# A change to a kernel

A Trainium2 kernel in raw Bass. Each change is traced through the code before it is run; then its result is given, and at the end why.

## The inputs

The reference program's inputs, by name, type and shape:

~~~text
L0_attn_x: float32 [8, 512, 128]
L0_attn_wavelengths: float32 [128]
L0_attn_phase_bias: float32 [128]
L0_attn_Wq: float32 [128, 128]
L0_attn_bq: float32 [128]
L0_attn_Wk: float32 [128, 128]
L0_attn_bk: float32 [128]
L0_attn_Wv: float32 [128, 128]
L0_attn_bv: float32 [128]
L0_attn_Wo: float32 [128, 128]
L0_attn_bo: float32 [128]
L0_ffn_gate_w: float32 [8, 128]
L0_ffn_expert_w: float32 [8, 128, 128]
L1_attn_W_in: float32 [128, 512]
L1_attn_K_conv: float32 [4, 1, 256]
L1_attn_b_conv: float32 [256]
L1_attn_W_x: float32 [128, 96]
L1_attn_W_dt: float32 [64, 256]
L1_attn_b_dt: float32 [256]
L1_attn_A_log: float32 [256, 16]
L1_attn_D: float32 [256]
L1_attn_W_out: float32 [256, 128]
L1_attn_b_out: float32 [128]
L1_ffn_sim_matrix: float32 [128, 16]
L1_ffn_gates: float32 [16]
L1_ffn_q_proj: float32 [16, 128, 64]
L1_ffn_k_proj: float32 [16, 128, 64]
L1_ffn_v_proj: float32 [16, 128, 64]
L1_ffn_o_proj: float32 [16, 64, 128]
~~~

## The kernel

This version passes the check below. Parts that the changes do not touch are left out, as marked.

~~~python
from contextlib import ExitStack
import math
import numpy as np
import concourse.bass as bass
from concourse import mybir
F32 = mybir.dt.float32
BF16 = mybir.dt.bfloat16
ALU = mybir.AluOpType
ACT = mybir.ActivationFunctionType
AX = mybir.AxisListType.X
P = 128
NB = 8
L = 512
NT = L // P
E1 = 8
E2 = 16
HD = 64
NS = 16
DI = 256
NH = DI // P
DR = 64
W3 = 96
# ... lines 23 to 30 left out
def seen(count):
    return count + HEAD
PAIRS = E2 // 2
UNIT = E2 + PAIRS
AHEAD = 2
def experts_at(r, b):
    base = 2 * NB * E1 + r * NB * UNIT
    return base + (b * UNIT - PAIRS if b else 0)
# ... lines 39 to 55 left out
    for steps, start, at in gens:
# ... lines 57 to 62 left out
FFN = NB * E1
HALF = GROUP * E1
FFN_CLOCK = range(-HALF, FFN + 4)
def ffn_clock(front, front_at, *more):
    return [(front(G), HALF * (G - 1), front_at) for G in range(NB // GROUP)] + list(more)
# ... lines 68 to 71 left out
UNITS = NH * NS
ALL = NB * UNITS
ON_POOL = (2, 5, 8, 11, 14)
HRING = 8
# ... lines 76 to 82 stand in the diff
def products(k, pool):
    return sum(on_pool(i) == pool for i in range(k))
def states_on_dve(s):
    return s - states_on_pool(s)
def states_on_pool(s):
    return sum(i % NS in ON_POOL for i in range(s))
def sum_at(k):
# ... lines 90 to 96 stand in the diff
    there = [turn[1:] for turn in TURNS if FRONT_IN[turn[1]] == i]
    BEFORE7.update(zip(there[1:], there))
# ... lines 99 to 106 stand in the diff
def finish(steps):
    for _ in steps:
        pass
def overlapped(front, main):
    finish(front(0, 0))
    for b in range(NB):
        main(b, b % 2, front(b + 1, 1 - b % 2) if b + 1 < NB else iter(()))
# ... lines 114 to 120 left out
def macaron(nc, x, wl, phase, WqT, bq, WkT, bk, Wv, bv, WoT, bo, gateT, expT, W_in, K_conv, b_conv, W_x,
            W_dt, b_dt, A_log, D, W_out, b_out, sim, gates, wqkv, wo2, out):
    with ExitStack() as ctx:
# ... lines 124 to 133 left out
        ident = sb("ident", [P, P])
# ... lines 135 to 157 left out
        win_sb = sb("win_sb", [P, 2 * DI])
        wx_sb = sb("wx_sb", [P, DR + 2 * NS])
        wdt_sb = sb("wdt_sb", [DR + 1, DI])
        wout_sb = sb("wout_sb", [P, NH, P])
# ... lines 162 to 165 left out
        bout3 = sb("bout3", [3, L], BF16)
        ones3 = sb("ones3", [3, L], BF16)
# ... lines 168 to 176 left out
        xn = sb("xn", [P, NT, P])
# ... lines 178 to 192 left out
        whole = [both[:, 2 + i, :] for i in range(2)]
# ... lines 194 to 209 left out
        xpad = sb("xpad", [P, L + 4])
        rstd_s, nmr_s = (sb(n, [P, NB, NT]) for n in ("rstd_s", "nmr_s"))
        th = sb("th", [P, L])
        thr = sb("thr", [P, L])
        u2 = [sb(f"u2{i}", [P, NH, L]) for i in range(2)]
        g2 = [sb(f"g2{i}", [P, NH, L]) for i in range(2)]
        dlt = sb("dlt", [DR + 1, L])
        az = sb("az", [P, L])
        ez = sb("ez", [P, L])
        lz = sb("lz", [P, L])
        dt_ = [sb(f"dt{i}", [P, NH, L]) for i in range(2)]
        du = [sb(f"du{i}", [P, NH, L]) for i in range(2)]
        less = sb("less", [64, 32], BF16)
# ... lines 223 to 225 left out
        yg = both[:, DRING + HRING:16, :]
# ... lines 227 to 231 left out
        bc_dram = nc.dram_tensor("bc_dram", [NB, 2 * NS, L], F32).ap()
        bc_rows = xnT[0][0:2 * NS, :]
        hs = [sb(f"hs{i}", [P, L]) for i in range(HRING - RING)] + xe
        bcT3 = wT3
        Cs = [at2[:], qk_sb[:].rearrange("p j c -> p (j c)")]
        xn_odd = prob[0][:].rearrange("p (j c) -> p j c", j=NT)
        bias_rest, bias_part, bias_own = (t[0:3, 0:P + DI] for t in (az, ez, lz))
        taps = both[:, 8:10, :]
# ... lines 240 to 246 stand in the diff
        w_in = plain("w_in")
        set_pool, set_dve, set_pe, set_act = (plain(n) for n in ("set_pool", "set_dve", "set_pe", "set_act"))
        chain_dve = plain("chain_dve")
# ... lines 250 to 252 left out
        rows_out = plain("rows_out")
# ... lines 254 to 256 left out
        bc_out = plain("bc_out")
# ... lines 258 to 268 left out
        xT_sb = sem("xT_sb")
# ... lines 270 to 274 left out
        wT_sb = sem("wT_sb")
        bc_ps = sem("bc_ps")
        xe_made = sem("xe_made")
        xe_used = sem("xe_used")
        acc_ps = sem("acc_ps")
        acc_used = sem("acc_used")
# ... lines 281 to 284 left out
        qkv_sb, qkT_ps, qkT_sb, sc_ps, nmax_made, prob_made, pT_ps, pT_sb, at_ps, at_sb = (
            sem(n) for n in ("qkv_sb", "qkT_ps", "qkT_sb", "sc_ps", "nmax_made", "prob_made", "pT_ps", "pT_sb", "at_ps", "at_sb"))
        nmr_made, bank7_ps, part_ps, dlt_sb, g_made, th_made, thr_made, u_made, Du_done, ez_made, ln_made, dt_made, gates_made, \
            bcT_sb, C_ps, dA_made, dB_made, h_made, hc_dve, hc_pool, hc_used, yg_made = (
                sem(n) for n in ("nmr_made", "bank7_ps", "part_ps", "dlt_sb", "g_made", "th_made", "thr_made", "u_made", "Du_done", "ez_made",
# ... lines 290 to 311 left out
        def seq(b):
            return xs[:, bass.ds(b * L, L)]
# ... lines 314 to 318 left out
        def _(sp):
            def load_x(b):
                sp.dma_start(xs[:, b * L:(b + 1) * L].rearrange("p (j c) -> p j c", j=NT), xr[b]).then_inc(x_in[b // GROUP], 16)
            for b in range(GROUP):
                load_x(b)
            for dst, src in ffn_loads:
                sp.dma_start(dst, src).then_inc(w_ffn, 16)
            for s in progress:
                sp.sem_inc(s, HEAD)
            for b in range(GROUP, NB):
                load_x(b)
            with nc.allow_non_contiguous_dma(reason="small vectors, one element to a partition"):
                for dst, src in loads:
                    sp.dma_start(dst, src).then_inc(w_in, 16)
            def store(b):
                sp.wait_ge(acc_used, seen(5 * NB + b + 1))
                sp.dma_start(outr[b], xs[:, b * L:(b + 1) * L].rearrange("p (j c) -> p j c", j=NT)).then_inc(stored, 16)
            def rows_to_dram(r, b):
                sp.wait_ge(rows_made, seen(r * NB + b + 1))
                sp.dma_start(w_rows[r * NB + b], rows_sb[b % 2]).then_inc(rows_out, 16)
            def widen(r, m):
                n = r * NB * E2 + m
                c, e = divmod(m, E2)
                if e == 0:
                    sp.wait_ge(rows_out, 16 * (r * NB + c + 1))
                if n >= SLOTS:
                    sp.wait_ge(xe_made, seen(expert_before(r, m)))
                else:
                    sp.wait_ge(xe_made, seen(2 * FFN - GSLOTS + n + 1))
                sp.dma_start(wide[n % SLOTS], w_rows[r * NB + c, e:e + 1, :].to_broadcast([P, L])).then_inc(wide_in[n % SLOTS], 16)
            def bc_to_dram(b):
                sp.wait_ge(dlt_sb, seen(2 * (b + 1)))
                sp.dma_start(bc_dram[b], bc_rows).then_inc(bc_out, 16)
            def widen_B(s):
# ... lines 353 to 358 stand in the diff
            def widen_C(s):
                b, e = divmod(s, NS)
# ... lines 361 to 370 stand in the diff
                    if U % 2 == 0 and 0 <= (U + 6) // 2 < NB * NS and (U + 6) // 2 % NS in ON_POOL:
                        widen_C((U + 6) // 2)
            def ffn(r):
                for n in range(r * FFN, (r + 1) * FFN):
                    b, e = divmod(n, E1)
                    if b % GROUP == 0 and e == 0:
                        sp.wait_ge(gT_sb, seen(b // GROUP + 1))
                        for q in range(GROUP):
                            sp.dma_start(g_dram[b + q].rearrange("e (j t) -> j e t", j=NT), grows[q * NT * E1:(q + 1) * NT * E1, :]).then_inc(g_out, 16)
                    if e == 0:
                        sp.wait_ge(g_out, 16 * (b // GROUP + 1) * GROUP)
                    if n >= GSLOTS:
                        sp.wait_ge(xe_made, seen(n + 1 - GSLOTS))
                    sp.dma_start(gwide[n % GSLOTS], g_dram[b, e:e + 1, :].to_broadcast([P, L])).then_inc(gwide_in[n % GSLOTS], 16)
# ... lines 385 to 399 left out
            sp.wait_ge(stored, 16 * NB)
        @block.gpsimd
        def _(pool):
# ... lines 403 to 445 left out
            def norms(layer):
                for b in range(1 if layer == 3 else 0, NB):
                    rstd_of(layer * NB + b)
                    if layer in (3, 5):
                        invn_of((layer // 4) * NB + b)
                    if layer == 3 and b >= LEAD:
# ... lines 452 to 465 stand in the diff
                        pool.wait_ge(gates_made, seen(NH * b + h + 1))
                    pool.wait_ge(B_in[s % RING], 16 * (s // RING + 1))
                    if k >= DRING:
                        pool.wait_ge(h_made, seen(k + 1 - DRING))
                    pool.tensor_tensor(dB[k % DRING], du[b % 2][:, h, :], Bs[s % RING][:], ALU.mult).then_inc(dB_made, 1)
                def times_C(k):
                    n = states_on_pool(k // NH)
                    pool.wait_ge(C_in[n % 2], 16 * (n // 2 + 1))
                    pool.wait_ge(h_made, seen(k + 1))
# ... lines 475 to 481 stand in the diff
                    for k in (U - 4, U - 3):
                        if 0 <= k < ALL and on_pool(k) and U == k + 3 + k % NH:
                            times_C(k)
                    due(steps, U)
            def scan_weights():
                for k in range(4):
                    pool.tensor_tensor(wcv[:, k, :], win_sb[:, 0:DI], tap_rows[k // 2][:, (k % 2) * DI:(k % 2 + 1) * DI], ALU.mult)
                pool.tensor_tensor(Dmat[:], ident[:].unsqueeze(1).to_broadcast([P, NH, P]), D_sb[:].unsqueeze(2).to_broadcast([P, NH, P]), ALU.mult)
# ... lines 490 to 515 left out
        def _(act):
            act.preload_act_table_set("exp_and_others")
            def xT_copy(g, par, reader=None, count=None, ps=0):
# ... lines 519 to 521 left out
                act.activation(xnT[par][:], bank[ps][:], ACT.Copy).then_inc(xT_sb, 1)
            def ffn(layer, r):
                def front(G):
                    def normed(s):
# ... lines 526 to 528 left out
                        for j in range(NT):
                            k = NT * s + j
                            act.activation((xn_odd if s % 2 else xn)[:, j, :], tile(GROUP * G + s, j), ACT.Identity,
                                           bias=gnmr[:, k:k + 1], scale=grstd[:, k:k + 1]).then_inc(xn_made, 1)
                    def turned(s):
                        b = GROUP * G + s
                        act.wait_ge(xT_ps, seen(layer * NB + b + 1))
                        act.activation(gxT[b], bank[0][:], ACT.Copy).then_inc(xT_sb, 1)
# ... lines 537 to 568 left out
                steps = ffn_clock(front, (6, 7, 8, 9, 10, 11, 17, 21), (prep(), HALF, (4, 10)) if layer == 0 else (routed(3, 0, early=True), HALF, (7, 17, 21, 25)))
                for u in FFN_CLOCK:
                    due(steps, u)
            def attention(layer):
                def front(b, par):
                    xT_copy(layer * NB + b, par, v_ps, b - 1)
                    yield
                    act.wait_ge(s_ps, seen(NT * b))
                    for k in range(4):
                        act.wait_ge(frac_made, seen(4 * b + k + 1))
                        act.activation(feat[:, k, :], frac[:, k, :], ACT.Sin, scale=TURN).then_inc(feat_made, 1)
                    yield
                def main(b, par, ahead):
                    act.wait_ge(acc_ps, seen(b))
                    for k in range(NT):
                        act.wait_ge(s_ps, seen(NT * b + k + 1))
                        act.activation(PT[:, k, :], bank[2 + k % 2][:], ACT.Exp, scale=1.0 / math.sqrt(P)).then_inc(p_made, 1)
# ... lines 586 to 588 left out
            def routed(layer, r, early=False):
                def front(b):
                    n = r * NB + b
                    act.wait_ge(xe_made, seen(experts_at(r, b - 2) + E2 if b > 1 else 0))
                    xT_copy(layer * NB + b, b % 2, ps=1)
                    yield
                    act.wait_ge(ex_in, seen(n + 1))
                    act.activation(ex[:], lg[:], ACT.Exp).then_inc(ex_out, 1)
                    yield
                    act.wait_ge(rows_ps, seen(n + 1))
                    if n > 1:
                        act.wait_ge(rows_out, 16 * (n - 1))
                    act.activation(rows_sb[b % 2], bank[1][0:E2, :], ACT.Copy).then_inc(rows_made, 1)
                    yield
                    act.wait_ge(wT_ps, seen(n + 1))
                    act.wait_ge(bc_ps, seen(PAIRS * max(0, n - 2)))
                    act.activation(wT3[b % 3][:], bank[1][0:W3, 0:L // 2].bitcast(BF16), ACT.Copy).then_inc(wT_sb, 1)
                    yield
                if early:
                    return front(0)
                def back(b):
                    n = r * NB + b
                    act.wait_ge(qkT_ps, seen(n + 1))
                    act.activation(qT[:], bank[0][0:HD, :], ACT.Copy).then_inc(qkT_sb, 1)
                    act.activation(kT[:], bank[0][HD:P, :], ACT.Copy).then_inc(qkT_sb, 1)
                    yield
                    for t in range(NT):
                        w = (t + 1) * P
                        act.wait_ge(nmax_made, seen(NT * n + t + 1))
                        act.wait_ge(pT_ps, seen(NT * n + t - 1))
                        act.activation(prob[t % 2][:, 0:w], bank[6][:, 0:w], ACT.Exp, bias=nmax[:, t:t + 1],
                                       scale=HD ** -0.5, accum_out=dens[:, t:t + 1]).then_inc(prob_made, 1)
                        yield
                        act.wait_ge(pT_ps, seen(NT * n + t + 1))
                        act.wait_ge(at_ps, seen(NT * n + t - 1))
                        act.activation(prT[t % 2][:, 0:w], bank[0][:, 0:w], ACT.Copy).then_inc(pT_sb, 1)
                        yield
                    act.wait_ge(at_ps, seen(NT * (n + 1)))
                    act.activation(at2[:], bank[7][:], ACT.Copy).then_inc(at_sb, 1)
                    yield
                def qkv_copies(b):
                    act.wait_ge(xe_used, seen(experts_at(r, b) + E2))
                    for h in range(2):
                        qkv = bank[4 + h][:, 0:2 * 3 * HD].rearrange("p (j c) -> p j c", j=2)
                        act.activation(qk_sb[:, 2 * h:2 * h + 2, :], qkv[:, :, 0:P], ACT.Copy).then_inc(qkv_sb, 1)
# ... lines 634 to 644 stand in the diff
                    act.wait_ge(xT_ps, seen(g))
                    for j in range(NT):
# ... lines 647 to 674 stand in the diff
                    act.preload_act_table_set("natural_log_exp_and_others")
# ... lines 676 to 682 stand in the diff
                        act.wait_ge(ez_made, seen(n + 2))
                        act.wait_ge(dt_made, seen(NH * b + h))
                        act.activation(lz[:], ez[:], ACT.Ln, bias=1.0).then_inc(ln_made, 1)
                        yield
                    act.preload_act_table_set("exp_and_others")
# ... lines 688 to 695 stand in the diff
                        act.wait_ge(dt_made, seen(NH * b + h + 1))
# ... lines 697 to 703 stand in the diff
                    due(steps, U)
            for layer, work in enumerate((lambda: ffn(0, 0), lambda: attention(1), lambda: ffn(2, 1),
                                          lambda: routed(3, 0), lambda: scan(4), lambda: routed(5, 1))):
# ... lines 707 to 709 left out
        def _(pe):
            def xT(g, ps=0):
                pe.wait_ge(xT_sb, seen(g))
# ... lines 713 to 716 left out
            def logits(g, n, par, w, e):
                pe.wait_ge(xT_sb, seen(g + 1))
                pe.wait_ge(wT_sb, seen(n))
# ... lines 720 to 722 left out
            def ffn(layer, r):
                base = r * FFN
                def front(G):
                    def turned(s):
                        g = layer * NB + GROUP * G + s
                        pe.wait_ge(xT_sb, seen(g))
# ... lines 729 to 732 left out
                    def scored(s):
                        b = GROUP * G + s
                        pe.wait_ge(xT_sb, seen(layer * NB + b + 1))
# ... lines 736 to 787 left out
                steps = ffn_clock(front, (7, 8, 9, 10, 11, 12, 20), (prep(), HALF, (5, 9)) if layer == 0 else (routed(3, 0, early=True), HALF, (6, 8, 20, 23)))
# ... lines 789 to 792 left out
            def attention(layer):
                def front(b, par):
                    g = layer * NB + b
                    xT(g)
                    yield
                    pe.wait_ge(xT_sb, seen(g + 1))
                    for k, w in enumerate((wq_sb, wk_sb)):
                        pe.wait_ge(turn_used, seen(2 * b - 1 + k))
                        pe.matmul(bank[4 + k][:], w[:], xnT[par][:], start=True, stop=True).then_inc(qk_ps, 1)
                    yield
                    pe.wait_ge(v_made, seen(b))
                    for j in range(NT):
                        m = pe.matmul(bank[6][:, j * P:(j + 1) * P], xnT[par][:, j * P:(j + 1) * P], wvo[:], start=True, stop=True)
                    m.then_inc(v_ps, 1)
                    yield
# ... lines 808 to 827 left out
            def routed(layer, r, early=False):
                base = experts_at(r, 0)
                def front(b):
                    n = r * NB + b
                    g = layer * NB + b
                    pe.wait_ge(wT_sb, seen(n))
                    if early:
                        pe.wait_ge(gT_sb, seen(4))
                    xT(g, ps=1)
                    yield
                    logits(g, n, b % 2, simn, E2)
                    yield
                    pe.wait_ge(w3_made, seen(2 * n + 1))
                    for j in range(NT):
                        m = pe.transpose(bank[1][0:E2, j * P:(j + 1) * P], wts[:, j, :], ident[:])
                    m.then_inc(rows_ps, 1)
                    yield
                    pe.wait_ge(w3_made, seen(2 * n + 2))
                    pe.wait_ge(rows_made, seen(n + 1))
                    parts = bank[1][0:W3, 0:L // 2].bitcast(BF16)
                    for j in range(NT):
                        m = pe.transpose(parts[:, j * P:(j + 1) * P], w3[:, j, :], identb[:])
                    m.then_inc(wT_ps, 1)
                    yield
                if early:
                    return front(0)
                def back(b):
# ... lines 855 to 871 left out
                    def attended(t):
                        if t == 0:
                            pe.wait_ge(acc_used, seen(g))
# ... lines 875 to 878 left out
                        m.then_inc(at_ps, 1)
                    pe.wait_ge(qkv_sb, seen(6 * (n + 1)))
# ... lines 881 to 907 left out
                def unit(i, b, e):
                    pe.wait_ge(xe_made, seen(base + i + 1))
                    if e == 0:
                        pe.wait_ge(qkv_sb, seen(6 * (r * NB + b)))
                    for j in range(NT):
# ... lines 913 to 916 left out
                        else:
                            m = pe.matmul(bank[7][:, j * P:(j + 1) * P], x_e, wo2_sb[:, e - E2, :],
                                          start=(e == E2 and j == 0), stop=(e == UNIT - 1 and j == NT - 1))
                    m.then_inc(xe_used, 1)
                def spread(c, k):
                    p = c * PAIRS + k
                    if p > 1:
                        q, m = divmod(p - 2, PAIRS)
# ... lines 925 to 930 stand in the diff
                    if ahead is not None and (u + AHEAD) % UNIT >= E2:
                        spread((u + AHEAD) // UNIT - 1, (u + AHEAD) % UNIT - E2)
# ... lines 933 to 939 stand in the diff
                    last, c = BEFORE7[name, b]
                    h = int(last[-1]) if last[-1] in "01" else 0
                    if last == "xT":
                        pe.wait_ge(xT_sb, seen(layer * NB + c + 1))
                    elif last == "dlt":
                        pe.wait_ge(bcT_sb, seen(3 * (c + 1)))
                    elif last == "out":
                        pe.wait_ge(acc_used, seen(layer * NB + c + 1))
                    else:
                        pe.wait_ge({"conv": u_made, "res": g_made, "z": dt_made}[last[:-1]], seen(NH * c + h + 1))
# ... lines 950 to 964 stand in the diff
                            if tap == 1:
                                yield
# ... lines 967 to 1006 stand in the diff
                        pe.wait_ge(bcT_sb, seen(3 * (s // NS + 1)))
                    if d >= 2:
                        pe.wait_ge(hc_dve, seen(NH * (d - 1)))
                    pe.matmul(C_bank[d % 2][:], pick[:, NS + s % NS, :], bcT3[s // NS % 3][:], start=True, stop=True).then_inc(C_ps, 1)
                def skip_u(b, h):
                    pe.wait_ge(u_made, seen(NH * b + h + 1))
                    if b:
                        pe.wait_ge(yg_made, seen(NH * (b - 1) + h + 1))
                    pe.matmul(bank[4 + h][:], Dmat[:, h, :], u2[b % 2][:, h, :], start=True, stop=False).then_inc(Du_done, 1)
                def sum_of(k):
# ... lines 1017 to 1023 stand in the diff
                            skip_u(U // UNITS, h)
                    for k in range(max(0, U - 8), min(ALL, U)):
                        if sum_at(k) == U:
                            sum_of(k)
                    if 0 <= U + 1 < ALL and U % 2 and not on_pool(U + 1):
                        spread_C((U + 1) // 2)
                    due(steps, U)
            for layer, work in enumerate((lambda: ffn(0, 0), lambda: attention(1), lambda: ffn(2, 1),
                                          lambda: routed(3, 0), lambda: scan(4), lambda: routed(5, 1))):
# ... lines 1033 to 1035 left out
        def _(dve):
# ... lines 1037 to 1046 left out
            dve.tensor_copy(pick2[:].rearrange("k e a c -> k (e a) c"), pick32[:, 0:E2].unsqueeze(2).to_broadcast([W3, E2, HD])).then_inc(set_dve, 1)
            def moments(b, split, done):
# ... lines 1049 to 1060 left out
                dve.tensor_scalar(ve[:], mv[:, :, 1], EPS, None, ALU.add).then_inc(done, 1)
            def norm(g, b, split=False):
# ... lines 1063 to 1066 left out
                for j in range(NT):
                    dve.tensor_scalar(xn[:, j, :], tile(b, j), mv[:, j, 0:1], rstd[:, j:j + 1], ALU.subtract, ALU.mult).then_inc(xn_made, 1)
# ... lines 1069 to 1086 left out
            def ffn(layer, r):
                base = r * FFN
                def front(G):
# ... lines 1090 to 1167 left out
                steps = ffn_clock(front, (0, 1, 2, 3, 4, 6, 13, 14, 15, 16, 19, 20), (prep(), HALF, (1, 2, 7, 13, 19)) if layer == 0 else (routed(3, 0, early=True), HALF, (0, 1, 4, 5, 12, 13, 14, 16, 18, 20)))
# ... lines 1169 to 1180 left out
            def attention(layer):
                def front(b, par):
                    yield from norm(layer * NB + b, b)
                    for k in range(2):
                        dve.wait_ge(qk_ps, seen(2 * b + k + 1))
                        dve.wait_ge(frac_made, seen(4 * b + 2 * k))
                        dve.tensor_scalar(trn[0], bank[4 + k][:], turn[:, 0:1], turn[:, 1 + k:2 + k], ALU.mult, ALU.add).then_inc(turn_used, 1)
                        dve.wait_ge(turn_used, seen(2 * b + k + 1))
                        link(dve.tensor_scalar(trn[1], trn[0], 0.25, None, ALU.add))
                        for c in range(2):
                            link(dve.tensor_scalar(whole[c], trn[1 - c], ROUND, -ROUND, ALU.add, ALU.add))
                            dve.wait_ge(feat_made, seen(4 * b - 3 + 2 * k + c))
                            dve.tensor_tensor(frac[:, 2 * k + c, :], trn[1 - c], whole[c], ALU.subtract).then_inc(frac_made, 1)
                    yield
                    dve.wait_ge(v_ps, seen(b + 1))
                    dve.wait_ge(acc_ps, seen(b))
                    dve.tensor_tensor(vext[:, :, 0:P], bank[6][:].rearrange("p (j c) -> p j c", j=NT),
                                      brow[:].unsqueeze(1).to_broadcast([P, NT, P]), ALU.add).then_inc(v_made, 1)
                    yield
# ... lines 1200 to 1212 left out
            def routed(layer, r, early=False):
                base = experts_at(r, 0)
                def front(b):
# ... lines 1216 to 1250 left out
                def back(b):
                    n = r * NB + b
                    for t in range(NT):
                        dve.wait_ge(sc_ps, seen(NT * n + t + 1))
                        link(dve.tensor_reduce(smax[:, t:t + 1], bank[6][:, 0:(t + 1) * P], AX, ALU.max))
                        dve.tensor_scalar(nmax[:, t:t + 1], smax[:, t:t + 1], -HD ** -0.5, None, ALU.mult).then_inc(nmax_made, 1)
                        yield
                    dve.wait_ge(at_sb, seen(n + 1))
                    link(dve.tensor_scalar(rden[:], dens[:], 2.0, None, ALU.mult))
                    link(dve.reciprocal(rden[:], rden[:]))
                    yield
                    dve.wait_ge(xe_used, seen(pairs_at(r, b) + PAIRS))
                    for j in range(NT):
                        m = dve.scalar_tensor_tensor(tile(b, j), bank[7][:, j * P:(j + 1) * P], rden[:, j:j + 1], tile(b, j), ALU.mult, ALU.add)
                    m.then_inc(acc_used, 1)
                    yield
                    if layer == 3:
                        dve.wait_ge(acc_used, seen(layer * NB + b + 1))
                        yield from moments(b, True, sc_var)
                        yield
                        dve.wait_ge(sc_rstd, seen(b + 1))
                        dve.scalar_tensor_tensor(nmr_s[:, b, :], mv[:, :, 0], -1.0, rstd_s[:, b, :], ALU.mult, ALU.mult).then_inc(nmr_made, 1)
# ... lines 1273 to 1278 stand in the diff
                        b, e = divmod(u, UNIT)
                        if e == 0:
                            dve.wait_ge(xT_sb, seen(layer * NB + b + 1))
# ... lines 1282 to 1287 left out
                            w = wide[m % SLOTS]
                        else:
                            dve.wait_ge(bc_ps, seen(r * NB * PAIRS + (b - 1) * PAIRS + e - E2 + 1))
# ... lines 1291 to 1315 stand in the diff
                    for h in range(NH):
                        dve.wait_ge(hc_used, seen(sums_of(b, h)))
                        if b:
                            dve.wait_ge(acc_ps, seen(NB + b))
# ... lines 1320 to 1327 stand in the diff
                    dve.wait_ge(C_ps, seen(d + 1))
                    if k >= HRING:
                        dve.wait_ge(hc_used, seen(SUM_RANK[k - HRING]))
                    dve.tensor_tensor(hc[k % HRING], hs[k % HRING][:], C_bank[d % 2][:], ALU.mult).then_inc(hc_dve, 1)
                def scan_of(k):
                    dve.wait_ge(dA_made, seen(k + 1))
                    dve.wait_ge(dB_made, seen(k + 1))
                    if k >= HRING:
# ... lines 1336 to 1342 stand in the diff
                    if 0 <= U - 1 < ALL and not on_pool(U - 1):
                        times_C(U - 1)
                    due(steps, U)
            for layer, work in enumerate((lambda: ffn(0, 0), lambda: attention(1), lambda: ffn(2, 1),
                                          lambda: routed(3, 0), lambda: scan(4), lambda: routed(5, 1))):
                work()
                layer_end(dve, layer)
def kernel(**inputs):
# ... lines 1351 to 1369 left out
    for name, v in laid.items():
        v = _np.ascontiguousarray(v)
        arrays[f"in_{name}_dram"] = v
        args.append(nc.dram_tensor(f"in_{name}_dram", v.shape, _mybir.dt.from_np(v.dtype), kind="ExternalInput").ap())
    args.append(nc.dram_tensor("out_0_dram", (8, 512, 128), _mybir.dt.float32, kind="ExternalOutput").ap())
# ... lines 1375 to 1377 left out
~~~

## The check

Each version is built for the chip and then run in the instruction-level simulator with its race detector on. The run must end, and the outputs must be finite and agree with the reference within bounds. A version can fail by a data race, a semaphore race, a deadlock, NaN or inf, wrong values, a read of memory that it has not written, or a refusal by the build. The simulator fills memory that was never written with NaN and refuses most reads of bytes that still belong to an earlier tile.

## Change 1, to the kernel above

~~~diff
--- before.py
+++ after.py
@@ -76,7 +76,9 @@
 DRING = 6
 FRONT7 = {"xT": -11, "dlt": -8, "conv0": -7, "conv1": 2, "z0": 9, "z1": 12, "res0": 15, "res1": 17}
 OUT7 = 7
+SECOND7 = {"xT": -2, "dlt": 1, "conv0": 2, "conv1": 8, "z0": 12, "z1": 14, "res0": 16, "res1": 18}
 FRONT_IN = {"xT": 7, "dlt": 7, "conv0": 2, "conv1": 2, "z0": 2, "z1": 7, "res0": 2, "res1": 7, "out": 7}
+FIRST_IN = {7: 1, 2: 4}
 SCAN_CLOCK = range(-UNITS - 16, ALL + 12)
 def on_pool(k):
     return k % UNITS // NH in ON_POOL
@@ -90,7 +92,7 @@
     return max(k + (6 if on_pool(k) else 3), k // UNITS * UNITS + 7)
 SUM_ORDER = sorted(range(ALL), key=lambda k: (sum_at(k), k))
 SUM_RANK = {k: i + 1 for i, k in enumerate(SUM_ORDER)}
-TURNS = sorted([(UNITS * (b - 1) + at, name, b) for b in range(NB) for name, at in FRONT7.items()]
+TURNS = sorted([(UNITS * (b - 1) + at, name, b) for b in range(NB) for name, at in (SECOND7 if b == 1 else FRONT7).items()]
                + [(UNITS * (b + 1) + OUT7, "out", b) for b in range(NB)])
 BEFORE7 = {}
 for i in (2, 7):
@@ -99,8 +101,9 @@
 IN7 = {turn[1:]: i + 1 for i, turn in enumerate(t for t in TURNS if t[1] not in ("xT", "out"))}
 def sums_of(b, h):
     return max(SUM_RANK[b * UNITS + NH * s + h] for s in range(NS))
-def on_clock(front, front_at, back=None, back_at=()):
-    return ([(back(b), UNITS * (b + 1), back_at) for b in range(NB)] if back else []) + [(front(b), UNITS * (b - 1), front_at) for b in range(NB)]
+def on_clock(front, front_at, second_at, back=None, back_at=()):
+    return ([(back(b), UNITS * (b + 1), back_at) for b in range(NB)] if back else []) + [
+        (front(b), UNITS * (b - 1), second_at if b == 1 else front_at) for b in range(1, NB)]
 def step(steps, slot, at):
     if slot in at:
         next(steps, None)
@@ -240,7 +243,8 @@
         tap_rows = [hs[0], hs[1]]
         bank = [ctx.enter_context(nc.psum_tensor(f"bank{i}", [P, L], F32)) for i in range(8)]
         decay = [bank[0], bank[6]]
-        front_bank = {name: bank[i] for name, i in FRONT_IN.items()}
+        def front_bank(name, b):
+            return bank[FRONT_IN[name] if b else FIRST_IN[FRONT_IN[name]]]
         C_bank = [bank[3], bank[1]]
         x_in = [plain(f"x_in{i}") for i in range(2)]
         w_ffn = plain("w_ffn")
@@ -353,6 +357,8 @@
                 b, e = divmod(s, NS)
                 if e == 0:
                     sp.wait_ge(bc_out, 16 * (b + 1))
+                if s == 0:
+                    sp.wait_ge(at_ps, seen(NT * NB))
                 if s >= RING:
                     sp.wait_ge(dB_made, seen(NH * (s + 1 - RING)))
                 sp.dma_start(Bs[s % RING][:], bc_dram[b, e:e + 1, :].to_broadcast([P, L])).then_inc(B_in[s % RING], 16)
@@ -361,10 +367,13 @@
                 n = states_on_pool(s)
                 if n >= 2:
                     sp.wait_ge(hc_pool, seen(NH * (n - 1)))
+                else:
+                    sp.wait_ge(xe_made, seen(2 * FFN + NB * UNIT))
                 sp.dma_start(Cs[n % 2], bc_dram[b, NS + e:NS + e + 1, :].to_broadcast([P, L])).then_inc(C_in[n % 2], 16)
             def scan():
+                bc_to_dram(0)
                 for U in SCAN_CLOCK:
-                    if (U + 4) % UNITS == 0 and 0 <= (U + 4) // UNITS + 1 < NB:
+                    if (U - 5 if U < UNITS - 5 else U + 4) % UNITS == 0 and 0 <= (U + 4) // UNITS + 1 < NB:
                         bc_to_dram((U + 4) // UNITS + 1)
                     if U % 2 and 0 <= (U + 9) // 2 < NB * NS:
                         widen_B((U + 9) // 2)
@@ -452,14 +461,18 @@
                         scan_rstd(b - LEAD)
                 if layer == 3:
                     for b in range(NB - LEAD, NB):
+                        if b == NB - 1:
+                            finish(scan(4, early=True))
                         scan_rstd(b)
-            def scan(layer):
+            def scan(layer, early=False):
                 def front(b):
                     for h in range(NH):
                         pool.wait_ge(dt_made, seen(NH * b + h + 1))
                         pool.wait_ge(u_made, seen(NH * b + h + 1))
                         pool.tensor_tensor(du[b % 2][:, h, :], dt_[b % 2][:, h, :], u2[b % 2][:, h, :], ALU.mult).then_inc(gates_made, 1)
                         yield
+                if early:
+                    return front(0)
                 def dB_of(k):
                     b, s, h = k // UNITS, k // NH, k % NH
                     if k % UNITS < NH:
@@ -475,7 +488,7 @@
                     if k >= HRING:
                         pool.wait_ge(hc_used, seen(SUM_RANK[k - HRING]))
                     pool.tensor_tensor(hc[k % HRING], hs[k % HRING][:], Cs[n % 2], ALU.mult).then_inc(hc_pool, 1)
-                steps = on_clock(front, (15, 18))
+                steps = on_clock(front, (15, 18), (17, 19))
                 for U in SCAN_CLOCK:
                     if 0 <= U + 3 < ALL:
                         dB_of(U + 3)
@@ -634,11 +647,13 @@
                         for d in range(2):
                             act.activation(v2[:, 2 * h:2 * h + 2, d, :], qkv[:, :, P:3 * HD], ACT.Copy).then_inc(qkv_sb, 1)
                 steps = by_clock(front, 1 if layer == 3 else 0, (6, 14, 17, 19), back, (18, 22, 23, 25, 26, 28, 29, 31, 32, 34))
+                if layer == 3:
+                    steps.append((scan(4, early=True), UNIT * (NB - 1), (10, 14, 20, 21, 24, 27, 30, 33, 34, 35, 36, 38, 41)))
                 for u in CLOCK:
                     if u % UNIT == E2 and 0 <= u < UNIT * NB:
                         qkv_copies(u // UNIT)
                     due(steps, u)
-            def scan(layer):
+            def scan(layer, early=False):
                 def front(b):
                     g, par = layer * NB + b, b % 2
                     act.wait_ge(nmr_made, seen(b + 1))
@@ -647,28 +662,31 @@
                         act.activation(xn[:, j, :], tile(b, j), ACT.Identity, bias=nmr_s[:, b, j:j + 1], scale=rstd_s[:, b, j:j + 1]).then_inc(xn_made, 1)
                     yield
                     act.wait_ge(xT_ps, seen(g + 1))
-                    act.activation(xpad[:, 1:L + 1], front_bank["xT"][:], ACT.Copy).then_inc(xT_sb, 1)
+                    act.activation(xpad[:, 1:L + 1], front_bank("xT", b)[:], ACT.Copy).then_inc(xT_sb, 1)
                     yield
                     def tanh_u(h):
                         act.wait_ge(bank7_ps, seen(IN7[f"conv{h}", b]))
                         act.wait_ge(u_made, seen(NH * b + h))
-                        act.activation(th[:], front_bank[f"conv{h}"][:], ACT.Tanh, scale=0.5).then_inc(th_made, 1)
+                        act.activation(th[:], front_bank(f"conv{h}", b)[:], ACT.Tanh, scale=0.5).then_inc(th_made, 1)
                     if b == 0:
                         act.preload_act_table_set("exp_and_others")
+                        act.wait_ge(xe_made, seen(experts_at(0, NB - 2) + E2))
+                        act.wait_ge(bc_ps, seen(PAIRS * (NB - 1)))
+                        act.wait_ge(rows_out, 16 * NB)
                     act.wait_ge(bank7_ps, seen(IN7["dlt", b]))
                     if b >= 3:
                         act.wait_ge(C_ps, seen(states_on_dve(NS * (b - 2))))
-                    act.activation(bcT3[b % 3][0:32, :], front_bank["dlt"][DR:W3, :], ACT.Copy).then_inc(bcT_sb, 1)
-                    act.activation(dlt[0:DR, :], front_bank["dlt"][0:DR, :], ACT.Copy).then_inc(dlt_sb, 1)
+                    act.activation(bcT3[b % 3][0:32, :], front_bank("dlt", b)[DR:W3, :], ACT.Copy).then_inc(bcT_sb, 1)
+                    act.activation(dlt[0:DR, :], front_bank("dlt", b)[0:DR, :], ACT.Copy).then_inc(dlt_sb, 1)
                     if b:
                         act.wait_ge(bc_out, 16 * b)
-                    act.activation(bc_rows, front_bank["dlt"][DR:W3, :], ACT.Copy).then_inc(dlt_sb, 1)
+                    act.activation(bc_rows, front_bank("dlt", b)[DR:W3, :], ACT.Copy).then_inc(dlt_sb, 1)
                     yield
                     tanh_u(0)
                     yield
                     for part in (1, 2):
                         act.wait_ge(part_ps, seen(2 * b + part))
-                        act.activation(bcT3[b % 3][32 * part:32 * (part + 1), :], front_bank["dlt"][0:32, :], ACT.Copy).then_inc(bcT_sb, 1)
+                        act.activation(bcT3[b % 3][32 * part:32 * (part + 1), :], front_bank("dlt", b)[0:32, :], ACT.Copy).then_inc(bcT_sb, 1)
                         yield
                     tanh_u(1)
                     yield
@@ -676,7 +694,7 @@
                     for h in range(NH):
                         n = 2 * (NH * b + h)
                         act.wait_ge(bank7_ps, seen(IN7[f"z{h}", b]))
-                        act.activation(az[:], front_bank[f"z{h}"][:], ACT.Abs).then_inc(ez_made, 1)
+                        act.activation(az[:], front_bank(f"z{h}", b)[:], ACT.Abs).then_inc(ez_made, 1)
                         act.wait_ge(ez_made, seen(n + 1))
                         act.activation(ez[:], az[:], ACT.Exp, scale=-1.0).then_inc(ez_made, 1)
                         yield
@@ -688,8 +706,10 @@
                     for h in range(NH):
                         act.wait_ge(bank7_ps, seen(IN7[f"res{h}", b]))
                         act.wait_ge(g_made, seen(NH * b + h))
-                        act.activation(thr[:], front_bank[f"res{h}"][:], ACT.Tanh, scale=0.5).then_inc(thr_made, 1)
-                        yield
+                        act.activation(thr[:], front_bank(f"res{h}", b)[:], ACT.Tanh, scale=0.5).then_inc(thr_made, 1)
+                        yield
+                if early:
+                    return front(0)
                 def decay_of(k):
                     b, s, h = k // UNITS, k // NH % NS, k % NH
                     if s == 0:
@@ -697,7 +717,7 @@
                     if k >= len(decay):
                         act.wait_ge(h_made, seen(k + 1 - len(decay)))
                     act.activation(decay[k % len(decay)][:], dt_[b % 2][:, h, :], ACT.Exp, scale=A[:, h, s:s + 1]).then_inc(dA_made, 1)
-                steps = on_clock(front, (-13, -10, -6, -5, -2, 1, 4, 11, 12, 13, 14, 16, 19))
+                steps = on_clock(front, (-13, -10, -6, -5, -2, 1, 4, 11, 12, 13, 14, 16, 19), (-4, -1, 3, 4, 5, 7, 10, 13, 14, 15, 16, 17, 20))
                 for U in SCAN_CLOCK:
                     if 0 <= U + 1 < ALL:
                         decay_of(U + 1)
@@ -925,6 +945,8 @@
                         pe.wait_ge(xe_made, seen(pairs_at(r, q) + m + 1))
                     pe.matmul(bank[2 + p % 2][:], pick2[:, k, :, :].rearrange("p a c -> p (a c)"), wT3[c % 3][:], start=True, stop=True).then_inc(bc_ps, 1)
                 steps = by_clock(front, 1 if layer == 3 else 0, (5, 7, 16, 18), back, (18, 20, 23, 26, 28, 29, 30, 31, 32, 33))
+                if layer == 3:
+                    steps.append((scan(4, early=True), UNIT * (NB - 1), (12, 17, 18, 19, 22, 25, 26, 28, 32, 34, 37, 39)))
                 for u in CLOCK:
                     i = unit_at(u)
                     ahead = unit_at(u + AHEAD)
@@ -933,7 +955,7 @@
                     if i is not None:
                         unit(i, *divmod(u, UNIT))
                     due(steps, u)
-            def scan(layer):
+            def scan(layer, early=False):
                 def into_bank7(name, b):
                     if (name, b) not in BEFORE7:
                         return
@@ -950,15 +972,17 @@
                 def front(b):
                     g, par = layer * NB + b, b % 2
                     into_bank7("xT", b)
+                    if b == 0:
+                        pe.wait_ge(wT_sb, seen(NB))
                     for j in range(NT):
                         pe.wait_ge(xn_made, seen(NT * g + j + 1))
-                        m = pe.transpose(front_bank["xT"][:, j * P:(j + 1) * P], xn[:, j, :], ident[:])
+                        m = pe.transpose(front_bank("xT", b)[:, j * P:(j + 1) * P], xn[:, j, :], ident[:])
                     m.then_inc(xT_ps, 1)
                     yield
                     pe.wait_ge(xT_sb, seen(g + 1))
                     def conv(h):
                         into_bank7(f"conv{h}", b)
-                        to = front_bank[f"conv{h}"][:]
+                        to = front_bank(f"conv{h}", b)[:]
                         pe.matmul(to, bias3[:, P + h * P:P + (h + 1) * P], ones3[:], start=True, stop=False)
                         for tap in range(4):
                             m = pe.matmul(to, wcv[:, tap, h * P:(h + 1) * P], xpad[:, tap:tap + L], start=False, stop=(tap == 3))
@@ -967,40 +991,44 @@
                         m.then_inc(bank7_ps, 1)
                         yield
                     conv0 = conv(0)
+                    if b == 0:
+                        pe.wait_ge(qkv_sb, seen(6 * NB))
                     pe.wait_ge(xT_sb, seen(g + 1))
                     next(conv0)
                     yield
                     into_bank7("dlt", b)
-                    pe.matmul(front_bank["dlt"][0:W3, :], wx_sb[:], xpad[:, 1:L + 1], start=True, stop=True).then_inc(bank7_ps, 1)
+                    pe.matmul(front_bank("dlt", b)[0:W3, :], wx_sb[:], xpad[:, 1:L + 1], start=True, stop=True).then_inc(bank7_ps, 1)
                     yield
                     next(conv0)
                     yield
                     for part in range(2):
                         pe.wait_ge(dlt_sb, seen(2 * (b + 1)))
                         pe.wait_ge(bcT_sb, seen(3 * b + part + 1))
-                        pe.matmul(front_bank["dlt"][0:32, :], ident[0:32, 0:32], bc_rows, start=True, stop=False)
-                        m = pe.matmul(front_bank["dlt"][0:32, :], less[0:32 * (part + 1), :], bcT3[b % 3][0:32 * (part + 1), :], start=False, stop=True)
+                        pe.matmul(front_bank("dlt", b)[0:32, :], ident[0:32, 0:32], bc_rows, start=True, stop=False)
+                        m = pe.matmul(front_bank("dlt", b)[0:32, :], less[0:32 * (part + 1), :], bcT3[b % 3][0:32 * (part + 1), :], start=False, stop=True)
                         m.then_inc(part_ps, 1)
                         yield
                     yield from conv(1)
                     for h in range(NH):
                         into_bank7(f"z{h}", b)
-                        pe.matmul(front_bank[f"z{h}"][:], wdt_sb[:, h * P:(h + 1) * P], dlt[:], start=True, stop=True).then_inc(bank7_ps, 1)
+                        pe.matmul(front_bank(f"z{h}", b)[:], wdt_sb[:, h * P:(h + 1) * P], dlt[:], start=True, stop=True).then_inc(bank7_ps, 1)
                         yield
                     for h in range(NH):
                         into_bank7(f"res{h}", b)
-                        pe.matmul(front_bank[f"res{h}"][:], win_sb[:, DI + h * P:DI + (h + 1) * P], xpad[:, 1:L + 1], start=True, stop=True).then_inc(bank7_ps, 1)
+                        pe.matmul(front_bank(f"res{h}", b)[:], win_sb[:, DI + h * P:DI + (h + 1) * P], xpad[:, 1:L + 1], start=True, stop=True).then_inc(bank7_ps, 1)
                         yield
                 def back(b):
                     into_bank7("out", b)
-                    pe.matmul(front_bank["out"][:], ones3[:, 0:P], bout3[:], start=True, stop=False)
+                    pe.matmul(front_bank("out", b)[:], ones3[:, 0:P], bout3[:], start=True, stop=False)
                     for h in range(NH):
                         pe.wait_ge(yg_made, seen(NH * b + h + 1))
                         for j in range(NT):
-                            m = pe.matmul(front_bank["out"][:, j * P:(j + 1) * P], yg[:, h, j * P:(j + 1) * P], wout_sb[:, h, :],
+                            m = pe.matmul(front_bank("out", b)[:, j * P:(j + 1) * P], yg[:, h, j * P:(j + 1) * P], wout_sb[:, h, :],
                                           start=False, stop=(h == NH - 1 and j == NT - 1))
                     m.then_inc(acc_ps, 1)
                     yield
+                if early:
+                    return front(0)
                 def spread_C(s):
                     d = states_on_dve(s)
                     if s % NS == 0:
@@ -1017,7 +1045,7 @@
                     pool = on_pool(k)
                     pe.wait_ge(hc_pool if pool else hc_dve, seen(products(k + 1, pool)))
                     pe.matmul(bank[4 + k % NH][:], ident[:], hc[k % HRING], start=False, stop=(SUM_RANK[k] == sums_of(k // UNITS, k % NH))).then_inc(hc_used, 1)
-                steps = on_clock(front, (-11, -9, -8, -7, -4, -1, 0, 2, 9, 12, 15, 17), back, (OUT7,))
+                steps = on_clock(front, (-11, -9, -8, -7, -4, -1, 0, 2, 9, 12, 15, 17), (-2, 0, 1, 2, 4, 6, 7, 8, 12, 14, 16, 18), back, (OUT7,))
                 for U in SCAN_CLOCK:
                     for h in range(NH):
                         if 0 <= U < ALL and U % UNITS == 5 + h:
@@ -1273,6 +1301,8 @@
                         yield
                 steps = by_clock(front, 1 if layer == 3 else 0, (0, 1, 3, 4, 10, 11, 12, 13, 15, 16),
                                  back, (22, 25, 28, 31, 37, 50) + ((54, 55, 57) if layer == 3 else ()))
+                if layer == 3:
+                    steps.append((scan(4, early=True), UNIT * (NB - 1), (22, 31, 35, 37, 39, 42)))
                 for u in CLOCK:
                     i = unit_at(u)
                     if i is not None:
@@ -1291,25 +1321,25 @@
                             w = bank[2 + (e - E2) % 2][:]
                         dve.tensor_tensor(xe[i % RING][:], xnT[b % 2][:] if e < E2 else at2[:], w, ALU.mult).then_inc(xe_made, 1)
                     due(steps, u)
-            def scan(layer):
+            def scan(layer, early=False):
                 def front(b):
                     g, par = layer * NB + b, b % 2
                     def u_of(h):
                         dve.wait_ge(th_made, seen(NH * b + h + 1))
                         if b >= 2:
                             dve.wait_ge(Du_done, seen(NH * (b - 2) + h + 1))
-                        dve.scalar_tensor_tensor(u2[par][:, h, :], th[:], 1.0, front_bank[f"conv{h}"][:], ALU.add, ALU.mult).then_inc(u_made, 1)
+                        dve.scalar_tensor_tensor(u2[par][:, h, :], th[:], 1.0, front_bank(f"conv{h}", b)[:], ALU.add, ALU.mult).then_inc(u_made, 1)
                     u_of(0)
                     yield
                     u_of(1)
                     yield
                     for h in range(NH):
                         dve.wait_ge(ln_made, seen(NH * b + h + 1))
-                        dve.scalar_tensor_tensor(dt_[par][:, h, :], front_bank[f"z{h}"][:], 0.0, lz[:], ALU.max, ALU.add).then_inc(dt_made, 1)
+                        dve.scalar_tensor_tensor(dt_[par][:, h, :], front_bank(f"z{h}", b)[:], 0.0, lz[:], ALU.max, ALU.add).then_inc(dt_made, 1)
                         yield
                     for h in range(NH):
                         dve.wait_ge(thr_made, seen(NH * b + h + 1))
-                        dve.scalar_tensor_tensor(g2[par][:, h, :], thr[:], 1.0, front_bank[f"res{h}"][:], ALU.add, ALU.mult).then_inc(g_made, 1)
+                        dve.scalar_tensor_tensor(g2[par][:, h, :], thr[:], 1.0, front_bank(f"res{h}", b)[:], ALU.add, ALU.mult).then_inc(g_made, 1)
                         yield
                 def back(b):
                     par = b % 2
@@ -1320,8 +1350,10 @@
                         dve.scalar_tensor_tensor(yg[:, h, :], bank[4 + h][:], 0.25, g2[par][:, h, :], ALU.mult, ALU.mult).then_inc(yg_made, 1)
                         yield
                     dve.wait_ge(acc_ps, seen(NB + b + 1))
-                    dve.tensor_tensor(seq(b), seq(b), front_bank["out"][:], ALU.add).then_inc(acc_used, 1)
-                    yield
+                    dve.tensor_tensor(seq(b), seq(b), front_bank("out", b)[:], ALU.add).then_inc(acc_used, 1)
+                    yield
+                if early:
+                    return front(0)
                 def times_C(k):
                     dve.wait_ge(h_made, seen(k + 1))
                     d = states_on_dve(k // NH)
@@ -1336,7 +1368,7 @@
                         pool = on_pool(k - HRING)
                         dve.wait_ge(hc_pool if pool else hc_dve, seen(products(k - HRING + 1, pool)))
                     dve.tensor_tensor_scan(hs[k % HRING][:], decay[k % len(decay)][:], dB[k % DRING], 0.0, ALU.mult, ALU.add).then_inc(h_made, 1)
-                steps = on_clock(front, (-3, 6, 13, 16, 18, 20), back, (4, 5, 10))
+                steps = on_clock(front, (-3, 6, 13, 16, 18, 20), (5, 11, 15, 17, 19, 21), back, (4, 5, 10))
                 for U in SCAN_CLOCK:
                     if 0 <= U < ALL:
                         scan_of(U)
~~~

### Trace

1. Hunks in order.
- Constants: `SECOND7` (turn times for b=1) and `FIRST_IN` (bank 7→1, 2→4 for b=0). `TURNS`, and so `BEFORE7` and `IN7`, take the new times.
- `on_clock` takes `second_at`; fronts run for b=1..7 only.
- `front_bank` becomes a function of (name, b).
- SP: `widen_B` waits on `at_ps` at s=0; `widen_C` waits on `xe_made` for its first two states; `scan` opens with `bc_to_dram(0)` and its later condition changes.
- Pool: the early front(0) runs inside `norms(3)`, before `scan_rstd(7)`.
- ACT, PE, DVE: `scan(4, early=True)` is appended to the steps of routed layer 3 at base 24*7=168. New waits go on `xe_made`, `bc_ps`, `rows_out`, `wT_sb` and `qkv_sb`.
- The rest renames `front_bank[...]` and adds second slot lists.

2. Do the slot lists match the yields? PE front has xT, conv0a, dlt, conv0b, two parts, conv1a, conv1b, z0, z1, res0, res1: 12 steps against 12 slots in both lists. For b=1 they fall at -2, 0, 1, 2, 4, 6, 7, 8, 12, 14, 16, 18. `bank7_ps` rises at dlt 1, conv0 2, conv1 8, z0 12, z1 14, res0 16, res1 18, exactly `SECOND7`. `IN7` agrees with the issue order.

3. Bank 1 for b=0. The routed front uses it for xT, logits, rows and wT. PE runs `pe.wait_ge(wT_sb, seen(NB))` before the transpose, and ACT's wT copy of n=7 is the eighth increment, so the last routed reader is done. Afterwards `C_bank[1]` is bank 1, first written by `spread_C(1)` at U=1 (d=1, no `hc_dve` wait). Could it meet DVE's read of res1? At U=-2, `into_bank7("xT", 1)` has predecessor ("res1", 0) and waits `g_made` for 2; DVE increments that after its read, which itself follows `thr_made`. Bank 1 is free by then.

4. Bank 4 for b=0. Routed qkv lives in banks 4 and 5, and conv0 is preceded by `pe.wait_ge(qkv_sb, seen(6 * NB))`. Those copies are issued at u=184; PE's wait is at u=185. `skip_u(0,0)` at U=5 writes bank 4 later; the same `g_made` 2 wait precedes it on PE. This holds.

5. `bcT3[0]` is `wT3[0]`, last used for c=6. ACT waits `bc_ps` for 8*7=56, which covers c=0..6. `bc_rows` is `xnT[0]`, last used by b=6; `xe_made` to `experts_at(0, 6) + E2` covers DVE's reads, and the b=6 logits precede the b=7 transpose on PE, whose count ACT has passed. `xn` is rewritten only after `xT_ps` 32, so layer 3's last transpose has read it.

6. Could Pool block the routed layer? `finish(scan(4, early=True))` waits `dt_made` 2, made by DVE at u=168+37. DVE first needs `sc_rstd` 8 at about slot 57 of back(7). `scan_rstd(6)` precedes `finish`. On the printed lines no cycle appears; `by_clock` and `CLOCK` are left out.

7. `Cs`: at2 and qk_sb. `widen_C` waits `xe_made` 128+192=320, all routed products. The last pairs read at2, which follows `at_sb` and so PE's reads of qk_sb. Covered. What `Bs` aliases is in left-out lines.

8. SP `scan`: is each `bc_to_dram(b)` issued once? UNITS=2*16=32 and `SCAN_CLOCK = range(-UNITS - 16, ALL + 12)` starts at -48, unchanged. The condition is `(U - 5 if U < UNITS - 5 else U + 4) % UNITS == 0 and 0 <= (U + 4) // UNITS + 1 < NB`.
- U=5: 0 % 32 = 0; 9//32+1 = 1, so b=1. Intended.
- U=28: 32 % 32 = 0; 32//32+1 = 2, so b=2. Intended.
- U=188: 192 % 32 = 0; 192//32+1 = 7, so b=7, the last.
- U=-27: -32 % 32 = 0; (-23)//32 = -1, plus 1 is 0, and `0 <= 0` holds. So `bc_to_dram(0)` is issued a second time.
The old form hit b=0 once, at U=-36. The new one issues it explicitly and again at U=-27.

9. What orders the two copies? Each runs `sp.wait_ge(dlt_sb, seen(2 * (b + 1)))`, that is 2 for both, then `sp.dma_start(bc_dram[b], bc_rows).then_inc(bc_out, 16)`. No `bc_out` wait lies between: `widen_B` first runs at U=-9. `widen_C` at U even starts from (U+6)//2 = 2, so U=-2. Both DMAs write `bc_dram[0]`. The Trainium skill's DMA page states that two DMAs on one engine or queue are not ordered, only a completed semaphore orders them. The same bytes are therefore written twice unordered.

10. Consequences downstream. `widen_B(0)` waits `bc_out` 16, while both copies add 16 each; the skill page warns that two in-flight DMAs sharing a semaphore can fill the count together, and in any case the second copy may still be writing `bc_dram[0]` while the broadcast reads it. ACT front(1) waits `16 * b` = 16, then overwrites `bc_rows`; that wait alone does not cover the second copy. For b=1, `widen_B(16)` at U=23 waits 32, a count the two b=0 copies reach without the b=1 copy. All later `bc_out` waits stay one copy short.

11. Does equal data excuse it? The duplicate's values match, but the two writes to `bc_dram[0]` are unordered all the same. Even assuming FIFO completion on the queue would leave `bc_out` 16 meaning only the first copy.

12. Weighing. Banks, rings and turn order of the early front close on printed waits. The duplicated `bc_to_dram(0)` at U=-27 is certain on every schedule. Met first is the pair of unordered writes to `bc_dram[0]`, then the accesses behind the too-low `bc_out` waits. A semaphore complaint about `bc_out` is the second candidate, since the first wait on it comes later in SP's queue than the second copy. The forecast is a data race.

Verdict before the run: it fails with a data race (chance of passing: 7 in 100).

### Result

The version failed with a data race.

~~~text
RaceCondition: Single-core race (core 0)
WRITE(bc_dram) without proper synchronization with prior op WRITE(bc_dram) that updates bc_out to 16, but this WRITE only waited on bc_out >= 0. Both are SDMA packets (numbered per (queue, engine) ring, over the whole run, in the order their producers registered them): prior is packets on HWDGE queue of SP (qSPDynamicHW) engines 0,1,2,3,4,5,6,7,8,9,10,11,12,13,14,15 (#314 on engine 0); current is packets on HWDGE queue of SP (qSPDynamicHW) engines 0,1,2,3,4,5,6,7,8,9,10,11,12,13,14,15 (#315 on engine 0): same ring (engine 0), but no packet from #314 up to (not including) #315 carries DMB or WB [cut]
Prior Instruction I-713 :  SP DMACopy wait:S[dlt_sb]>=66 out=[dt.float32@bc_dram_set:[[512, 32], [1, 512]]] in=[dt.float32@xnT0_set:[[512, 32], [1, 512]]] queue=qSPDynamicHW mode=Copy oob_is_err=True cce_op=AluOpType.bypass single_packet=False ant_dge_precooked=True  update:S[bc_out]+=16
Current Instruction I-715 :  SP DMACopy wait:S[dlt_sb]>=66 out=[dt.float32@bc_dram_set:[[512, 32], [1, 512]]] in=[dt.float32@xnT0_set:[[512, 32], [1, 512]]] queue=qSPDynamicHW mode=Copy oob_is_err=True cce_op=AluOpType.bypass single_packet=False ant_dge_precooked=True  update:S[bc_out]+=16
~~~

## Trying a fix

Steps 8 and 9 found it: I-713 and I-715 are the explicit `bc_to_dram(0)` and its repeat at U=-27, both on `dlt_sb` 66, unordered on `bc_dram`. The repair must issue block 0 once, so the clocked condition has to exclude it; the early call stays.

~~~diff
--- before.py
+++ after.py
@@ -374,5 +374,5 @@
                 bc_to_dram(0)
                 for U in SCAN_CLOCK:
-                    if (U - 5 if U < UNITS - 5 else U + 4) % UNITS == 0 and 0 <= (U + 4) // UNITS + 1 < NB:
+                    if (U - 5 if U < UNITS - 5 else U + 4) % UNITS == 0 and 0 < (U + 4) // UNITS + 1 < NB:
                         bc_to_dram((U + 4) // UNITS + 1)
                     if U % 2 and 0 <= (U + 9) // 2 < NB * NS:
~~~

With `0 <` the clock issues blocks 1 to 7 at U=5, 28, 60 and on to 188, and block 0 comes only from the explicit call. Each `bc_out` wait then counts one copy per block again. No count or space grows. The remaining risk is a second fault behind the first, such as the later use of banks 7, 2 and 3 after the routed layer, whose ordering likely rests on left-out lines. Chance of passing: 76 in 100.

The patched version failed with a data race.

~~~text
PsumBankConflict: PSUM bank conflict (core 0): DVE READ(bank1) and the earlier PE WRITE(bank1) both use PSUM bank 1, partitions 0-31, and nothing orders them: the earlier instruction is PE instruction #2288 and engine DVE is only synchronized with PE instructions through #2281. Two engines may not access one 2048-byte PSUM bank within the same 32-partition quadrant at the same time, reads included and whether or not their bytes overlap (here partitions 0-127 on PE and 0-127 on DVE): the bank is one single-ported RAM per partition and the hardware does not arbitrate. On trn2 the NEFF runs to completion and NRT reports TRAINIUM_NC_ERROR_TYPE_PSUM_COLLISION (NRT_EXEC_COMPLETED_WITH_ERR, code 1004), a colliding read can return corrupted data and a colliding Activation or DVE write is mostly dropped; measured for every pairing of a PE write, an Activation read or write and a DVE read or write in one block, clean across quadrants and across banks. Order the two with a semaphore wait, or put them on different banks. (neuron-cc's scheduler fences such pairs, in a pass concourse does not run;
~~~

### A second try, on top of the first

The first fault is gone, and another that it hid now shows: the message names bank 1, not `bc_dram`, and is cut after the advice. `front_bank(name, b)` takes `FIRST_IN` for every name at b=0, and `FIRST_IN[7]` is 1, so `front_bank("out", 0)` is `bank[1]`. `back(0)` runs at U=32+7=39, when `C_bank[1]`, also `bank[1]`, is in use by the scan. `into_bank7("out", 0)` orders bank 7 only, so PE #2288, most likely an `out` matmul, is unordered with the DVE read, most likely in `times_C`; DVE knows PE through #2281. The line at fault is the `return` in `front_bank`. The output is no part of the early front, so "out" must stay in bank 7 for every block, where its turn is already kept.

~~~diff
--- before.py
+++ after.py
@@ -245,5 +245,5 @@
         decay = [bank[0], bank[6]]
         def front_bank(name, b):
-            return bank[FRONT_IN[name] if b else FIRST_IN[FRONT_IN[name]]]
+            return bank[FRONT_IN[name] if b or name == "out" else FIRST_IN[FRONT_IN[name]]]
         C_bank = [bank[3], bank[1]]
         x_in = [plain(f"x_in{i}") for i in range(2)]
~~~

PE's output matmuls and DVE's addition for block 0 both call `front_bank`, so both return to bank 7, where `BEFORE7` supplies the turn before and `acc_used` the turn after. Bank 1 is left to the early front and then to `C_bank`. No count changes. A later fault in the scan, or at the hand-over to layer 5, could still be hidden, but the rest of block 0 and the later blocks use the banks as before. Chance of passing: 87 in 100.

The patched version passed the check.

The run confirms both repairs together; no run tested the second line without the first, and the patched version was not run on a chip. It cures both faults: block 0 is copied once, and its output returns to the bank whose turns are kept. No order is added and nothing of the change is given up: the early front stays in banks 1 and 4. The first try says that the clocked condition has to exclude block 0, but by the printed loop the explicit call could have been dropped instead: the clock would then issue block 0 once, at U=-27, still ahead of `widen_B(0)` at U=-9. No run tested that.

## Why change 1 failed

The Trainium skill's DMA page decides the first fault: only a completed semaphore orders one DMA's write after another DMA's write. Before, the clock gave block 0 once. On a chip the two copies could fill the 16 of `bc_out` together and let `widen_B(0)` pass early.

Its PSUM page decides the second: two engines on one bank and quadrant need a semaphore. Before, the output lay in bank 7, away from `C_bank`.

The trace in hindsight. The forecast was right: step 8 decided it, and steps 9 and 10 follow.

Step 3 stops too soon. "Bank 1 is free by then" holds for the early front's own uses, but it, like step 12's "close on printed waits", leaves out block 0's out matmuls, which the new function also moves. State 19 has d=13, so its C sits in bank 1, where DVE multiplies by it at U=39 and 40, while the out matmuls come at U=39. The first try's run showed that second fault. Step 6 rested on the left-out `by_clock` and `CLOCK`, and step 7 left open what `Bs` aliases; the patched version's pass shows no fault there.

To carry over. When one trip of a loop is moved in front of it and the loop condition is rewritten, evaluate the new condition over the whole range, negative trips included, and count how often each block is issued against the semaphore counts later waits expect. When a bank choice becomes a function of block, check it for every name that calls it.
